# A change to a kernel

A Trainium2 kernel in Tile for eight cores. Each change is traced through the code before it is run; then its result is given, and at the end why.

## The reference

~~~python
import numpy as np
import jax
import jax.numpy as jnp
def _softmax(x, axis=-1):
    return jax.nn.softmax(x, axis=axis)
def _gelu(x):
    return jax.nn.gelu(x, approximate=True)
def _silu(x):
    return jax.nn.silu(x)
def _sigmoid(x):
    return jax.nn.sigmoid(x)
def _layernorm(x, axis=-1, eps=1e-05):
    m = jnp.mean(x, axis=axis, keepdims=True)
    v = jnp.var(x, axis=axis, keepdims=True)
    return (x - m) / jnp.sqrt(v + eps)
def _scatter_add(tgt, idx, src, axis=0):
    return tgt.at[idx].add(src)
def _segment_sum(src, seg, n):
    return jax.ops.segment_sum(src, seg, n)
kernel_name = 'mk_pixart_resid_d1_seqx_r4_3f8715'
def setup_float32(seed: int=0):
    np.random.seed(seed)
    _w = jnp.asarray
    def _rec_inputs():
        import jax
        import jax.numpy as jnp
        _rk = jax.random.key(0)
        x = -0.0002928 + 1 * jax.random.normal(jax.random.fold_in(_rk, 1), (16, 128, 256), jnp.float32)
        _lenS = 128 - jax.random.randint(jax.random.fold_in(_rk, 7), (16,), 0, max(1, 128 // 4) + 1, jnp.int32)
        _lenS2 = 128 - jax.random.randint(jax.random.fold_in(_rk, 8), (16,), 0, max(1, 128 // 4) + 1, jnp.int32)
        _ctx_1024P = jax.random.normal(jax.random.fold_in(_rk, 11), (16, 16, 256), jnp.float32)
        _ctx_1024c = jax.random.dirichlet(jax.random.fold_in(_rk, 511), 0.3 * jnp.ones((16,), jnp.float32), (16, 128))
        _ctx_1024t = jnp.einsum('bsk,bkd->bsd', _ctx_1024c, _ctx_1024P)
        _ctx_1024t = _ctx_1024t * jax.lax.rsqrt(jnp.mean(jnp.square(_ctx_1024t)) + 1e-12) * 0.953939
        ctx_1024 = -1.39393e-06 + 0.999914 * (_ctx_1024t + 0.3 * jax.random.normal(jax.random.fold_in(_rk, 611), (16, 128, 256), jnp.float32))
        condB_tau = jax.random.uniform(jax.random.fold_in(_rk, 12), (16,), jnp.float32, 0.0, 1.23395)
        fside_BxS2_0 = -0.00205293 + 0.99739 * jax.random.normal(jax.random.fold_in(_rk, 13), (16, 128), jnp.float32)
        return (x, ctx_1024, condB_tau, fside_BxS2_0)
    x, ctx_1024, condB_tau, fside_BxS2_0 = _rec_inputs()
    def _L0_xcond_setup():
        import jax, jax.numpy as jnp
        import numpy as np
        B, S, D, H = (2, 512, 256, 16)
        DK = D // H
        def _split_heads(x):
            b, s, _ = x.shape
            return x.reshape(b, s, H, DK).transpose(0, 2, 1, 3)
        key = jax.random.key(0)
        ks = jax.random.split(key, 14)
        inp = {'query': jax.random.normal(ks[0], (B, S, D), jnp.float32), 'key': jax.random.normal(ks[1], (B, S, D), jnp.float32), 'value': jax.random.normal(ks[2], (B, S, D), jnp.float32), 'tau': jax.random.uniform(ks[3], (B, 1), jnp.float32, 0.5, 1.5), 'delta': jax.random.normal(ks[4], (B, S), jnp.float32)}
        sc = 1.0 / np.sqrt(D)
        for i, name in enumerate(['q', 'k', 'v', 'o']):
            inp[f'W{name}'] = jax.random.normal(ks[5 + 2 * i], (D, D), jnp.float32) * sc
            inp[f'b{name}'] = jax.random.normal(ks[6 + 2 * i], (D,), jnp.float32) * 0.01
        return inp
    _L0_xcond_all = _L0_xcond_setup()
    _L0_xcond_in = {k: v for k, v in _L0_xcond_all.items() if k in ('Wq', 'bq', 'Wk', 'bk', 'Wv', 'bv', 'Wo', 'bo')}
    del _L0_xcond_all
    def _L0_ffn_setup():
        import jax, jax.numpy as jnp
        import numpy as np
        E = 8
        K = 2
        D = 256
        P = 1024
        key = jax.random.key(0)
        ks = jax.random.split(key, 8)
        s = lambda fan_in: 1.0 / np.sqrt(fan_in)
        x = jax.random.normal(ks[0], (2, 512, D), dtype=jnp.float32)
        W1 = jax.random.normal(ks[1], (E, D, P), dtype=jnp.float32) * s(D)
        b1 = jax.random.normal(ks[2], (E, P), dtype=jnp.float32) * 0.01
        W2 = jax.random.normal(ks[3], (E, P, D), dtype=jnp.float32) * s(P)
        b2 = jax.random.normal(ks[4], (E, D), dtype=jnp.float32) * 0.01
        Wr = jax.random.normal(ks[5], (D, E), dtype=jnp.float32) * s(D)
        br = jax.random.normal(ks[6], (E,), dtype=jnp.float32) * 0.01
        return {'x': x, 'W1': W1, 'b1': b1, 'W2': W2, 'b2': b2, 'Wr': Wr, 'br': br}
    _L0_ffn_all = _L0_ffn_setup()
    _L0_ffn_in = {k: v for k, v in _L0_ffn_all.items() if k in ('W1', 'b1', 'W2', 'b2', 'Wr', 'br')}
    del _L0_ffn_all
    return {'x': x, 'ctx_1024': ctx_1024, 'condB_tau': condB_tau, 'fside_BxS2_0': fside_BxS2_0, 'L0_xcond_Wq': _L0_xcond_in['Wq'], 'L0_xcond_bq': _L0_xcond_in['bq'], 'L0_xcond_Wk': _L0_xcond_in['Wk'], 'L0_xcond_bk': _L0_xcond_in['bk'], 'L0_xcond_Wv': _L0_xcond_in['Wv'], 'L0_xcond_bv': _L0_xcond_in['bv'], 'L0_xcond_Wo': _L0_xcond_in['Wo'], 'L0_xcond_bo': _L0_xcond_in['bo'], 'L0_ffn_W1': _L0_ffn_in['W1'], 'L0_ffn_b1': _L0_ffn_in['b1'], 'L0_ffn_W2': _L0_ffn_in['W2'], 'L0_ffn_b2': _L0_ffn_in['b2'], 'L0_ffn_Wr': _L0_ffn_in['Wr'], 'L0_ffn_br': _L0_ffn_in['br']}
def reference_float32(x, ctx_1024, condB_tau, fside_BxS2_0, L0_xcond_Wq, L0_xcond_bq, L0_xcond_Wk, L0_xcond_bk, L0_xcond_Wv, L0_xcond_bv, L0_xcond_Wo, L0_xcond_bo, L0_ffn_W1, L0_ffn_b1, L0_ffn_W2, L0_ffn_b2, L0_ffn_Wr, L0_ffn_br):
    import jax
    import jax.numpy as jnp
    def _L0_xcond_ref(query, key, value, tau, delta, Wq, bq, Wk, bk, Wv, bv, Wo, bo):
        import jax, jax.numpy as jnp
        import numpy as np
        B, S, D, H = (2, 512, 256, 16)
        DK = D // H
        def _split_heads(x):
            b, s, _ = x.shape
            return x.reshape(b, s, H, DK).transpose(0, 2, 1, 3)
        q = _split_heads(query @ Wq.T + bq)
        k = _split_heads(key @ Wk.T + bk)
        v = _split_heads(value @ Wv.T + bv)
        scores = jnp.einsum('bhqd,bhkd->bhqk', q, k)
        scores = scores * tau[:, :, None, None] + delta[:, None, None, :]
        scores = scores / jnp.sqrt(jnp.asarray(DK, scores.dtype))
        p_attn = jax.nn.softmax(scores, axis=-1)
        x = jnp.einsum('bhqk,bhkd->bhqd', p_attn, v)
        x = x.transpose(0, 2, 1, 3).reshape(query.shape[0], -1, H * DK)
        return x @ Wo.T + bo
    def _L0_ffn_ref(x, W1, b1, W2, b2, Wr, br):
        import jax, jax.numpy as jnp
        import numpy as np
        E = 8
        K = 2
        D = 256
        P = 1024
        B, S, _ = x.shape
        xf = x.reshape(B * S, D)
        scores = xf @ Wr + br
        _, top_idx = jax.lax.top_k(scores, K)
        mask = jax.nn.one_hot(top_idx, E, dtype=scores.dtype).sum(-2) > 0
        router_weights = jax.nn.softmax(jnp.where(mask, scores, -jnp.inf), axis=-1)
        h = jax.nn.gelu(jnp.einsum('td,edp->etp', xf, W1) + b1[:, None, :])
        y = jnp.einsum('etp,epd->etd', h, W2) + b2[:, None, :]
        out = jnp.einsum('te,etd->td', router_weights, y)
        return out.reshape(B, S, D)
    x = x + _L0_xcond_ref(_layernorm(x, axis=-1), ctx_1024, ctx_1024, condB_tau[:, None], fside_BxS2_0, L0_xcond_Wq, L0_xcond_bq, L0_xcond_Wk, L0_xcond_bk, L0_xcond_Wv, L0_xcond_bv, L0_xcond_Wo, L0_xcond_bo)
    x = x + _L0_ffn_ref(_layernorm(x, axis=-1), L0_ffn_W1, L0_ffn_b1, L0_ffn_W2, L0_ffn_b2, L0_ffn_Wr, L0_ffn_br)
    return x
_drawn_inputs = setup_float32
def setup_float32(seed=0):
    import zlib
    import numpy as np
    out = dict(_drawn_inputs(seed))
    spreads = {}
    factors = {'L0_xcond_bq': 7.725, 'L0_xcond_bk': 8.0, 'L0_ffn_b1': 8.0, 'L0_ffn_b2': 8.0}
    for name, (base, spread) in spreads.items():
        noise = np.random.default_rng([zlib.crc32(name.encode()), seed]).standard_normal(out[name].shape)
        drawn = base * np.exp(spread * noise) if base else spread * noise
        out[name] = jnp.asarray(drawn.astype(out[name].dtype))
    for name, factor in factors.items():
        out[name] = (out[name] * factor).astype(out[name].dtype)
    return out
def setup_inputs():
    return {k: jnp.asarray(v).astype(jnp.bfloat16) for k, v in setup_float32(0).items()}
def reference(**inputs):
    out = reference_float32(**{k: v.astype(jnp.float32) for k, v in inputs.items()})
    return jax.tree.map(lambda v: v.astype(jnp.bfloat16), out)
~~~

## The kernel

This version passes the check below.

~~~python
import concourse.bass as bass
from concourse import mybir
from concourse.libnrt import PhysicalAddress, get_dma_mask_from_physical, logical_to_physical_core_id
BF = mybir.dt.bfloat16
F32 = mybir.dt.float32
F16 = mybir.dt.float16
I32 = mybir.dt.int32
U32 = mybir.dt.uint32
AF = mybir.ActivationFunctionType
OP = mybir.AluOpType
AX = mybir.AxisListType
ET = mybir.EngineType
def input_shard_spec():
    c = ("core_a", "core_b", "hbm")
    return {
        "x": (c, None, None),
        "ctx_1024": (c, None, None),
        "condB_tau": (c,),
        "fside_BxS2_0": (c, None),
    }
def kernel(tc, ins, outs):
    nc = tc.nc
    with (
        tc.sbuf_pool(name="const", bufs=1) as cp,
        tc.sbuf_pool(name="work", bufs=2) as wp,
        tc.tile_pool(name="ps", bufs=1, space=bass.MemoryType.PSUM) as pp,
        tc.manual_schedule(engines={ET.PE, ET.DVE, ET.Activation, ET.Pool, ET.SP}),
    ):
        body(tc, nc, ins, outs[0], cp, wp, pp)
def body(tc, nc, ins, out, cp, wp, pp):
    nbuf = {"A": 2, "B": 3, "C": 2, "D": 1}
    def psum(tag, shape, dt=F32):
        return pp.tile(shape, dt, name="ps" + tag, tag=tag, bufs=nbuf[tag])
    def sb(name, shape, dt=BF):
        return cp.tile(shape, dt, name=name)
    vcopy = nc.vector.tensor_copy
    acopy = nc.scalar.copy
    mm = nc.tensor.matmul
    def zero(eng, ap):
        eng.memset(ap.bitcast(U32), 0)
    x, ctx = sb("x", [128, 2, 256]), sb("ctx", [128, 2, 256])
    W = {n: sb("W" + n, [128, 2, 256]) for n in "qkvo"}
    def loadw(eng, n):
        eng.dma_start(out=W[n][:], in_=ins["L0_xcond_W" + n][:, :].rearrange("(t p) i -> p t i", p=128))
    ones = sb("ones", [128, 128])
    nc.gpsimd.memset(ones[:], 1.0)
    ident = sb("ident", [128, 128])
    nc.gpsimd.affine_select(out=ident[:], in_=ones[:], pattern=[[1, 128]], compare_op=OP.is_equal, fill=0.0, base=0, channel_multiplier=-1)
    warm = sb("warm", [128, 512])
    zero(nc.vector, warm[:])
    aug = sb("aug", [128, 2, 16, 32])
    augr = sb("augr", [128, 2, 2, 128])
    dl = sb("dl", [2, 2, 128])
    bop = sb("bop", [128, 256])
    zero(nc.gpsimd, aug[:])
    zero(nc.vector, dl[:])
    zero(nc.vector, bop[:])
    tau = sb("tau", [128, 2])
    bvb = sb("bvb", [128, 256])
    nc.sync.dma_start(out=x[:], in_=ins["x"][:, :, :].rearrange("b s d -> s b d"))
    nc.scalar.dma_start(out=ctx[:], in_=ins["ctx_1024"][:, :, :].rearrange("b s d -> s b d"))
    loadw(nc.sync, "k")
    nc.scalar.preload_act_table_set("natural_log_exp_and_others")
    loadw(nc.sync, "q")
    nc.sync.dma_start(out=tau[:], in_=ins["condB_tau"][:].unsqueeze(0).broadcast_to([128, 2]))
    nc.sync.dma_start(out=dl[1:2], in_=ins["fside_BxS2_0"][:, :].unsqueeze(0))
    nc.sync.dma_start(out=aug[0:1, 0, :, 0:16], in_=ins["L0_xcond_bq"][:].rearrange("(o h c) -> o h c", o=1, c=16))
    nc.sync.dma_start(out=aug[0:1, 1, :, 0:16], in_=ins["L0_xcond_bk"][:].rearrange("(o h c) -> o h c", o=1, c=16))
    loadw(nc.sync, "v")
    nc.sync.dma_start(out=bvb[:], in_=ins["L0_xcond_bv"][:].unsqueeze(0).broadcast_to([128, 256]))
    loadw(nc.sync, "o")
    nc.sync.dma_start(out=bop[0:1, :], in_=ins["L0_xcond_bo"][:].unsqueeze(0))
    wkT = sb("wkT", [128, 2, 16, 32])
    wqT = sb("wqT", [128, 2, 16, 32])
    zero(nc.vector, augr[:])
    nc.vector.memset(augr[0:2], 1.0)
    eps = sb("eps", [128, 1], F32)
    nc.vector.memset(eps[:], 1e-5)
    nc.gpsimd.memset(aug[0:2, :, :, 16:17], 1.0)
    nc.gpsimd.memset(aug[0:1, :, :, 16:17], 0.0)
    zero(nc.gpsimd, wkT[:])
    zero(nc.gpsimd, wqT[:])
    nc.gpsimd.tensor_scalar(augr[0:2, 1], dl[:], 0.25, None, OP.mult)
    nc.gpsimd.memset(augr[0:1, 1], 1.0)
    nc.gpsimd.tensor_scalar(augr[0:1, 0], tau[0:1, :].unsqueeze(2).broadcast_to([1, 2, 128]), 0.25, None, OP.mult)
    msp = sb("msp", [128, 8, 128])
    zero(nc.gpsimd, msp[:])
    nsel = sb("nsel", [128, 4, 128])
    nc.gpsimd.memset(nsel[:], -1.0)
    nc.gpsimd.affine_select(out=nsel[:], in_=nsel[:], pattern=[[1, 4], [0, 128]], compare_op=OP.is_equal, fill=0.0, base=0, channel_multiplier=-1)
    va = sb("va", [128, 2, 16, 17])
    for b in range(2):
        nc.gpsimd.memset(va[:, b, :, 16:17], 1.0)
    wr = sb("wr", [128, 2, 8])
    nc.gpsimd.dma_start(out=wr[:], in_=ins["L0_ffn_Wr"][:, :].rearrange("(t p) e -> p t e", p=128))
    brb = sb("brb", [128, 8])
    nc.gpsimd.dma_start(out=brb[:], in_=ins["L0_ffn_br"][:].unsqueeze(0).broadcast_to([128, 8]))
    b1r = sb("b1r", [128, 128])
    zero(nc.gpsimd, b1r[64:128])
    nc.gpsimd.dma_start(out=b1r[0:64], in_=ins["L0_ffn_b1"][:, :].rearrange("e (j p) -> (e j) p", p=128))
    b2 = sb("b2", [8, 256])
    nc.gpsimd.dma_start(out=b2[:], in_=ins["L0_ffn_b2"][:, :])
    land = [sb(f"land{b}", [128, 7, 256]) for b in range(2)]
    w1, w2 = [], []
    for e in range(8):
        a = sb(f"w1_{e}", [128, 2, 1024])
        nc.sync.dma_start(out=a[:], in_=ins["L0_ffn_W1"][e].rearrange("(k p) n -> p k n", p=128))
        w1.append(a)
        b = sb(f"w2_{e}", [128, 8, 256])
        nc.sync.dma_start(out=b[:], in_=ins["L0_ffn_W2"][e].rearrange("(j p) d -> p j d", p=128))
        w2.append(b)
    def const_regs(eng, vals):
        r = {}
        for v in vals:
            r[v] = eng.alloc_register(f"c{v}")
            eng.reg_mov(r[v], v)
        return r
    cT = const_regs(nc.tensor, (1, 2, 256))
    cA = const_regs(nc.scalar, (1, 2, 256))
    cV = const_regs(nc.vector, (1, 2, 256))
    pw_ = psum("C", [128, 512])
    for i in range(6):
        mm(pw_[:], lhsT=warm[:, 0:128], rhs=warm[:], start=True, stop=True)
    mv1 = sb("mv1", [128, 2, 2], F32)
    lv1 = sb("lv1", [128, 2], F32)
    rs1 = sb("rs1", [128, 2], F32)
    rt1 = sb("rt1", [128, 2], F32)
    xs = sb("xs", [128, 2, 256])
    for b in range(2):
        st = wp.tile([128, 6], F32, name="st")
        nc.vector.bn_stats(st[:], x[:, b, :])
        nc.vector.bn_aggr(mv1[:, b, :], st[:])
    nc.scalar.activation(lv1[:], mv1[:, :, 1], AF.Ln, bias=eps[:])
    nc.scalar.activation(rs1[:], lv1[:], AF.Exp, scale=-0.5)
    ctxT, xsT = sb("ctxT", [128, 2, 256]), sb("xsT", [128, 2, 256])
    wvT, woT = sb("wvT", [128, 2, 256]), sb("woT", [128, 2, 256])
    def transp(src, tag):
        ps = psum(tag, [128, 2, 256], BF)
        for kt in range(2):
            for t in range(2):
                nc.tensor.transpose(ps[:, kt, t * 128 : (t + 1) * 128], src[:, t, kt * 128 : (kt + 1) * 128], ident[:])
        return ps
    def pad(dst, ps, cpy):
        for kt in range(2):
            cpy(out=dst[:, kt, :, 0:16], in_=ps[:, kt, :].rearrange("p (h c) -> p h c", c=16))
    p_ctx = transp(ctx, "A")
    p_wk = transp(W["k"], "B")
    p_wq = transp(W["q"], "B")
    vcopy(out=ctxT[:], in_=p_ctx[:])
    pad(wkT, p_wk, acopy)
    nc.vector.scalar_tensor_tensor(rt1[:], rs1[:], 0.25, tau[:], OP.mult, OP.mult)
    for b in range(2):
        nc.vector.tensor_scalar(xs[:, b, :], x[:, b, :], mv1[:, b, 0:1], rt1[:, b : b + 1], OP.subtract, OP.mult)
    pad(wqT, p_wq, acopy)
    qt, kt_ = sb("qt", [128, 4, 256]), sb("kt", [128, 4, 256])
    def proj(i, wT, src, dst, o2, tag, cpy):
        ps = psum(tag, [128, 2, 256])
        for o in range(2):
            sl = slice((o2 * 2 + o) * 4, (o2 * 2 + o) * 4 + 4)
            mm(ps[:, o, :], lhsT=aug[:, i, sl, :], rhs=augr[:, i], start=True, stop=False)
            for k in range(2):
                mm(ps[:, o, :], lhsT=wT[:, k, sl, :], rhs=src[:, k, :], start=False, stop=(k == 1))
        cpy(out=dst[:, o2 * 2 : o2 * 2 + 2, :], in_=ps[:])
    p_wv = transp(W["v"], "A")
    proj(1, wkT, ctxT, kt_, 0, "B", acopy)
    p_xs = transp(xs, "D")
    vcopy(out=xsT[:], in_=p_xs[:])
    proj(1, wkT, ctxT, kt_, 1, "B", vcopy)
    acopy(out=wvT[:], in_=p_wv[:])
    proj(0, wqT, xsT, qt, 0, "B", vcopy)
    proj(0, wqT, xsT, qt, 1, "B", acopy)
    for t in land:
        zero(nc.gpsimd, t[:])
    tri = sb("tri", [128, 128])
    nc.gpsimd.affine_select(out=tri[:], in_=ones[:], pattern=[[1, 128]], compare_op=OP.is_ge, fill=0.0, base=0, channel_multiplier=-1)
    iota8 = sb("iota8", [128, 8], F32)
    nc.gpsimd.iota(iota8[:], pattern=[[1, 8]], base=0, channel_multiplier=0, allow_small_or_imprecise_dtypes=True)
    iota256 = sb("iota256", [128, 256])
    nc.gpsimd.iota(iota256[:], pattern=[[1, 256]], base=1, channel_multiplier=0, allow_small_or_imprecise_dtypes=True)
    iota512 = sb("iota512", [128, 512], F16)
    nc.gpsimd.iota(iota512[:], pattern=[[1, 512]], base=1, channel_multiplier=0, allow_small_or_imprecise_dtypes=True)
    row0 = sb("row0", [128, 128])
    zero(nc.gpsimd, row0[:])
    nc.gpsimd.memset(row0[0:1], 1.0)
    o256 = sb("o256", [128, 128])
    nc.gpsimd.memset(o256[:], 1.0 / 256.0)
    groups = [(b, j) for b in range(2) for j in range(4)]
    S, T, PO, PT, MT = {}, {}, {}, {}, {}
    def score(g, tag, l, r, dct):
        b, j = groups[g]
        ps = psum(tag, [128, 4, 128])
        rows = slice(32 * j, 32 * j + 32)
        tb = slice(b * 128, b * 128 + 128)
        for o in range(4):
            mm(ps[:, o, :], lhsT=l[rows, o, tb], rhs=r[rows, o, tb], start=(o == 0), stop=(o == 3), skip_group_check=True)
        dct[g] = ps
    def scores(g):
        score(g, "B", qt, kt_, S)
    def scoresT(g):
        score(g, "A", kt_, qt, T)
    def rowmax(g):
        with nc.allow_low_precision(reason="row max in bf16"):
            nc.vector.tensor_reduce(out=msp[:, g, 0:4], in_=S[g][:], axis=AX.X, op=OP.max)
    def turnmax(g):
        ps = psum("D", [128, 128])
        mm(ps[:], lhsT=msp[:, g, :], rhs=ident[:], start=True, stop=True)
        mt = wp.tile([128, 128], BF, name="mt", bufs=2)
        acopy(out=mt[:], in_=ps[:])
        MT[g] = mt
    def submax(g):
        for o in range(4):
            mm(T[g][:, o, :], lhsT=nsel[:, o, :], rhs=MT[g][:], start=False, stop=True, skip_group_check=True)
        pt = wp.tile([128, 4, 128], BF, name="pt", bufs=3)
        nc.scalar.activation(pt[:], T[g][:], AF.Exp)
        PT[g] = pt
    def pv(g):
        b, j = groups[g]
        if j == 0:
            PO[b] = psum("C", [128, 16, 17])
        for o in range(4):
            h = o * 4 + j
            mm(PO[b][:, h, :], lhsT=PT[g][:, o, :], rhs=va[:, b, h, :], start=True, stop=True)
    x2 = sb("x2", [128, 2, 256], F32)
    x2T = sb("x2T", [128, 2, 2, 128], F32)
    mv2 = sb("mv2", [128, 2, 2], F32)
    lv2 = sb("lv2", [128, 2], F32)
    rs2 = sb("rs2", [128, 2], F32)
    xl = sb("xl", [128, 2, 256])
    lg = sb("lg", [128, 2, 8], F32)
    mx = sb("mx", [128, 2, 8], F32)
    ix = sb("ix", [128, 2, 8], U32)
    AT, PR, PX = {}, {}, {}
    ATT = {}
    def norm(b):
        po = PO[b]
        rec = wp.tile([128, 16], F32, name="rec")
        nc.vector.reciprocal(rec[:], po[:, :, 16])
        at = wp.tile([128, 256], BF, name="at")
        nc.vector.tensor_tensor(at[:].rearrange("p (h c) -> p h c", c=16), po[:, :, 0:16], rec[:].unsqueeze(2).broadcast_to([128, 16, 16]), OP.mult)
        pt_ = psum("D", [128, 2, 128], BF)
        for k in range(2):
            nc.tensor.transpose(pt_[:, k, :], at[:, k * 128 : k * 128 + 128], ident[:])
        AT[b] = pt_
    def outproj0(b):
        pr = psum("A", [128, 256])
        mm(pr[:], lhsT=row0[:], rhs=bop[:], start=True, stop=False)
        mm(pr[:], lhsT=ident[:], rhs=x[:, b, :], start=False, stop=False)
        PR[b] = pr
    def turn(b):
        atT = wp.tile([128, 2, 128], BF, name="atT")
        vcopy(out=atT[:], in_=AT[b][:])
        ATT[b] = atT
    def outproj(b):
        for k in range(2):
            mm(PR[b][:], lhsT=ATT[b][:, k, :], rhs=woT[:, k, :], start=False, stop=(k == 1))
    def wide(b):
        px = psum("B", [128, 2, 128])
        for d in range(2):
            ds_ = slice(d * 128, d * 128 + 128)
            mm(px[:, d, :], lhsT=bop[:, ds_], rhs=row0[:], start=True, stop=False)
            mm(px[:, d, :], lhsT=x[:, b, ds_], rhs=ident[:], start=False, stop=False)
            for k in range(2):
                mm(px[:, d, :], lhsT=woT[:, k, ds_], rhs=ATT[b][:, k, :], start=False, stop=(k == 1))
        acopy(out=x2T[:, b], in_=px[:])
    def stats2(b):
        st = wp.tile([128, 6], F32, name="st")
        nc.vector.bn_stats(st[:], PR[b][:])
        nc.vector.bn_aggr(mv2[:, b, :], st[:])
        nc.scalar.activation(lv2[:, b : b + 1], mv2[:, b, 1:2], AF.Ln, bias=eps[:])
        nc.scalar.activation(rs2[:, b : b + 1], lv2[:, b : b + 1], AF.Exp, scale=-0.5)
    def logits_mm(b):
        pl = psum("B", [128, 8])
        for k in range(2):
            mm(pl[:], lhsT=x2T[:, b, k, :], rhs=wrc[:, k, :], start=(k == 0), stop=(k == 1))
        return pl
    def logits(b, pl):
        nc.vector.scalar_tensor_tensor(lg[:, b, :], pl[:], rs2[:, b : b + 1], brb[:], OP.mult, OP.add)
        nc.vector.max(mx[:, b, :], lg[:, b, :])
        nc.vector.max_index(ix[:, b, :], mx[:, b, :], lg[:, b, :])
    def ln2(b):
        nc.vector.tensor_scalar(xl[:, b, :], PR[b][:], mv2[:, b, 0:1], rs2[:, b : b + 1], OP.subtract, OP.mult)
    for b in range(2):
        ps = psum("C", [128, 256])
        for k in range(2):
            mm(ps[:], lhsT=ctxT[:, k, b * 128 : b * 128 + 128], rhs=wvT[:, k, :], start=(k == 0), stop=(k == 1))
        nc.vector.tensor_tensor(va[:, b, :, 0:16], ps[:].rearrange("p (h c) -> p h c", c=16), bvb[:].rearrange("p (h c) -> p h c", c=16), OP.add)
    for g in range(3):
        scores(g)
    scoresT(0)
    rowmax(0)
    p_wo = transp(W["o"], "A")
    turnmax(0)
    pm = psum("D", [128, 2, 8])
    for k in range(2):
        mm(pm[:, 0, :], lhsT=o256[:], rhs=wr[:, k, :], start=(k == 0), stop=(k == 1))
    wrc = sb("wrc", [128, 2, 8], F32)
    nc.vector.tensor_tensor(wrc[:], wr[:], pm[:, 0:1, :].broadcast_to([128, 2, 8]), OP.subtract)
    pb = psum("C", [128, 2, 8], BF)
    for k in range(2):
        nc.tensor.transpose(pb[:, k, :], b2[:, k * 128 : k * 128 + 128], ident[0:8, 0:8])
    b2T = sb("b2T", [128, 2, 8], F32)
    acopy(out=b2T[:], in_=pb[:])
    rowmax(1)
    for g in range(8):
        if g + 2 < 8:
            rowmax(g + 2)
        if g + 1 < 8:
            turnmax(g + 1)
        submax(g)
        if g == 0:
            acopy(out=woT[:], in_=p_wo[:])
        if g == 7:
            norm(0)
        if g >= 1:
            pv(g - 1)
        if g + 1 < 8:
            scoresT(g + 1)
        if g + 3 < 8:
            scores(g + 3)
    pv(7)
    outproj0(0)
    turn(0)
    outproj(0)
    norm(1)
    stats2(0)
    wide(0)
    outproj0(1)
    turn(1)
    outproj(1)
    wide(1)
    pl0 = logits_mm(0)
    stats2(1)
    pl1 = logits_mm(1)
    logits(0, pl0)
    ln2(0)
    logits(1, pl1)
    for b in range(2):
        acopy(out=x2[:, b, :], in_=PR[b][:])
    pwarm = psum("C", [128, 512])
    for i in range(2):
        mm(pwarm[:], lhsT=warm[:, 0:128], rhs=warm[:], start=True, stop=True)
    hot = sb("hot", [128, 2, 2, 2, 8])
    hs = sb("hs", [128, 2, 2, 8])
    io_b = iota8[:].unsqueeze(1).unsqueeze(1).broadcast_to([128, 2, 2, 8])
    ix_b = ix[:, :, 0:2].unsqueeze(3).broadcast_to([128, 2, 2, 8])
    nc.vector.tensor_tensor(hot[:, :, :, 0, :], io_b, ix_b, OP.is_equal)
    nc.vector.tensor_tensor(hs[:, :, 0], hot[:, :, 0, 0], hot[:, :, 1, 0], OP.add)
    ln2(1)
    nc.vector.tensor_tensor(hot[:, :, :, 1, :], io_b, ix_b, OP.is_gt)
    dd = sb("dd", [128, 2], F32)
    nc.vector.tensor_tensor(dd[:], mx[:, :, 1], mx[:, :, 0], OP.subtract)
    ex = sb("ex", [128, 2], F32)
    nc.scalar.activation(ex[:], dd[:], AF.Exp)
    junk = sb("junk", [128, 1], F32)
    nc.scalar.activation(junk[:], eps[:], AF.Gelu_apprx_tanh)
    pc = psum("B", [128, 4, 8])
    mm(pc[:, 2, :], lhsT=ones[:], rhs=hs[:, 0, 0], start=True, stop=False)
    mm(pc[:, 2, :], lhsT=ones[:], rhs=hs[:, 1, 0], start=False, stop=True)
    mm(pc[:, 0, :], lhsT=tri[:], rhs=hs[:, 0, 0], start=True, stop=True)
    mm(pc[:, 1, :], lhsT=tri[:], rhs=hs[:, 1, 0], start=True, stop=False)
    mm(pc[:, 1, :], lhsT=ones[:], rhs=hs[:, 0, 0], start=False, stop=True)
    ci = sb("ci", [1, 16], I32)
    nc.vector.tensor_scalar(ci[:, 0:8], pc[0:1, 2, :], 1.0, None, OP.max)
    posm = sb("posm", [128, 2, 8], F32)
    nc.vector.tensor_tensor(posm[:], pc[:, 0:2, :], hs[:, :, 0, :], OP.mult)
    why = "counts and prefix sums of 256 tokens' two experts each"
    def load(engs, lo, hi, mn, mxv):
        _, v = nc.values_load_multi_w_load_instructions(
            ci[0:1, lo:hi], engines=engs, min_val=mn, max_val=mxv, skip_runtime_bounds_check_because=why)
        return v
    for i in range(3):
        mm(pwarm[:], lhsT=warm[:, 0:128], rhs=warm[:], start=True, stop=True)
    cnt = load([ET.PE, ET.Activation], 0, 8, 1, 256)
    t1 = [nc.tensor.shape_register(3 * e) for e in range(8)]
    tb_ = [nc.tensor.shape_register(3 * e + 1) for e in range(8)]
    t2 = [nc.tensor.shape_register(3 * e + 2) for e in range(8)]
    a2 = [nc.scalar.shape_register(e) for e in range(8)]
    v1 = [nc.vector.shape_register(2 * e) for e in range(8)]
    v2 = [nc.vector.shape_register(2 * e + 1) for e in range(8)]
    def s1(c, n):
        return [(c[1], n), (c[1], c[1]), (c[1], c[1]), (c[1], c[1])]
    def s2(c, n):
        return [(c[1], n), (c[256], c[2]), (c[1], c[1]), (c[1], c[1])]
    def sbc(c, n):
        return [(0, n), (c[1], c[2]), (c[1], c[1]), (c[1], c[1])]
    pgm = sb("pgm", [128, 8, 2, 256])
    def onehot(e, engs):
        for b, eng in enumerate(engs):
            eng.tensor_scalar(pgm[:, e, b, :], iota256[:], posm[:, b, e : e + 1], None, OP.is_equal)
    yb = [sb(f"yb{i}", [128, 2, 256]) for i in range(2)]
    for t in yb:
        zero(nc.gpsimd, t[:])
    ys = sb("ys", [128, 2, 768])
    XG, H = {}, {}
    def gather(e):
        nc.tensor.move_shape([t1[e], tb_[e], t2[e]], [s1(cT, cnt[e]), sbc(cT, cnt[e]), s2(cT, cnt[e])])
        px = psum("A", [128, 2, 256])
        for k in range(2):
            for b in range(2):
                mm(px[:, k, :].shape_from_register(t1[e]), lhsT=xl[:, b, k * 128 : k * 128 + 128],
                   rhs=pgm[:, e, b, :].shape_from_register(t1[e]), start=(b == 0), stop=(b == 1))
        nc.vector.move_shape([v1[e], v2[e]], [s1(cV, cntV[e]), s2(cV, cntV[e])])
        xg = wp.tile([128, 2, 256], BF, name="xg", bufs=3)
        vcopy(out=xg[:].shape_from_register(v2[e]), in_=px[:].shape_from_register(v2[e]))
        XG[e] = xg
    def mlp1(e):
        nc.scalar.move_shape([a2[e]], [s2(cA, cnt[e])])
        h = wp.tile([128, 8, 256], BF, name="h")
        xg = XG[e]
        for j2 in range(4):
            ps = psum("BBBD"[j2], [128, 2, 256])
            c = e * 8 + j2 * 2
            mm(ps[:].shape_from_register(t2[e]), lhsT=b1r[:],
               rhs=ident[:, c : c + 2].unsqueeze(2).broadcast_to([128, 2, 256]).shape_from_register(tb_[e]),
               start=True, stop=False, skip_group_check=True)
            for jj in range(2):
                j = j2 * 2 + jj
                for k in range(2):
                    mm(ps[:, jj, :].shape_from_register(t1[e]), lhsT=w1[e][:, k, j * 128 : j * 128 + 128],
                       rhs=xg[:, k, :].shape_from_register(t1[e]), start=False, stop=(k == 1), skip_group_check=True)
            nc.scalar.activation(h[:, j2 * 2 : j2 * 2 + 2, :].shape_from_register(a2[e]), ps[:].shape_from_register(a2[e]), AF.Gelu_apprx_tanh)
        H[e] = h
    def mlp2(e):
        py = psum("C", [128, 2, 256])
        h = H[e]
        for dt in range(2):
            for j in range(8):
                mm(py[:, dt, :].shape_from_register(t1[e]), lhsT=w2[e][:, j, dt * 128 : dt * 128 + 128],
                   rhs=h[:, j, :].shape_from_register(t1[e]), start=(j == 0), stop=(j == 7))
        for dt in range(2):
            nc.vector.tensor_scalar(yb[e % 2][:, dt, :].shape_from_register(v1[e]), py[:, dt, :].shape_from_register(v1[e]), b2T[:, dt, e : e + 1], None, OP.add)
        vcopy(out=ys[:, :, bass.ds(off[e], 256)], in_=yb[e % 2][:])
    wts = sb("wts", [128, 2, 2], F32)
    pw = sb("pw", [128, 2, 512])
    sw = sb("sw", [128, 4, 2, 128])
    def weights():
        cpos = sb("cpos", [128, 2, 8], F32)
        nc.vector.tensor_tensor(cpos[:], pc[:, 0:2, 0:8], offs[:].unsqueeze(1).broadcast_to([128, 2, 8]), OP.add)
        sp4 = sb("sp4", [128, 2, 2, 8], F32)
        nc.vector.tensor_tensor(sp4[:], hot[:, :, :, 0, :], cpos[:].unsqueeze(2).broadcast_to([128, 2, 2, 8]), OP.mult)
        sp = sb("sp", [128, 2, 2], F32)
        nc.vector.tensor_reduce(out=sp[:], in_=sp4[:], axis=AX.X, op=OP.add)
        nc.vector.tensor_scalar(dd[:], ex[:], 1.0, None, OP.add)
        nc.vector.reciprocal(wts[:, :, 0], dd[:])
        nc.vector.tensor_tensor(wts[:, :, 1], ex[:], wts[:, :, 0], OP.mult)
        return sp
    def weighted(b, sp):
        pa_ = wp.tile([128, 512], BF, name="pwa")
        pb_ = wp.tile([128, 512], BF, name="pwb")
        nc.vector.tensor_scalar(pa_[:], iota512[:], sp[:, b, 0:1], wts[:, b, 0:1], OP.is_equal, OP.mult)
        nc.vector.tensor_scalar(pb_[:], iota512[:], sp[:, b, 1:2], wts[:, b, 1:2], OP.is_equal, OP.mult)
        nc.vector.tensor_tensor(pw[:, b, :], pa_[:], pb_[:], OP.add)
    def turn_weights(c2):
        pt2 = psum("A", [128, 2, 2, 128], BF)
        for c in range(2):
            for b in range(2):
                i = c2 * 2 + c
                nc.tensor.transpose(pt2[:, c, b, :], pw[:, b, i * 128 : i * 128 + 128], ident[:])
        vcopy(out=sw[:, c2 * 2 : c2 * 2 + 2], in_=pt2[:])
    VV, VP = (nc.vector, nc.vector), (nc.vector, nc.gpsimd)
    onehot(0, VV)
    onehot(1, VV)
    cntV = load([ET.DVE], 0, 8, 1, 256)
    gather(0)
    nc.vector.tensor_tensor(hs[:, :, 1], hot[:, :, 0, 1], hot[:, :, 1, 1], OP.add)
    for b in range(2):
        mm(pc[:, 3, :], lhsT=ones[:], rhs=hs[:, b, 1], start=(b == 0), stop=(b == 1))
    gather(1)
    vcopy(out=ci[:, 8:16], in_=pc[0:1, 3, :])
    offs = sb("offs", [128, 8], F32)
    vcopy(out=offs[:], in_=pc[:, 3, :])
    sp = weights()
    off = load([ET.DVE], 8, 16, 0, 512)
    onehot(2, VP)
    mlp1(0)
    for e in range(1, 8):
        if e < 7:
            gather(e + 1)
        if e < 6:
            onehot(e + 2, VP)
        mlp1(e)
        if e in (2, 3):
            weighted(e - 2, sp)
        if e in (5, 6):
            turn_weights(e - 5)
        mlp2(e - 1)
    mlp2(7)
    yr = sb("yr", [128, 4, 256])
    for c2 in range(2):
        pt2 = psum("AB"[c2], [128, 2, 2, 128], BF)
        for c in range(2):
            for dt in range(2):
                i = c2 * 2 + c
                nc.tensor.transpose(pt2[:, c, dt, :], ys[:, dt, i * 128 : i * 128 + 128], ident[:])
        (vcopy if c2 else acopy)(out=yr[:, c2 * 2 : c2 * 2 + 2], in_=pt2[:].rearrange("p c t f -> p c (t f)"))
    ob = [sb(f"ob{b}", [128, 256]) for b in range(2)]
    for b in range(2):
        po = psum("C", [128, 256])
        for c in range(4):
            mm(po[:], lhsT=sw[:, c, b, :], rhs=yr[:, c, :], start=(c == 0), stop=(c == 3))
        nc.vector.tensor_tensor(ob[b][:], po[:], x2[:, b, :], OP.add)
    with tc.collective(replica_groups=[list(range(8))], shared_outs=[t[:] for t in land], sems=2) as cc:
        for arm in tc.SwitchCoreId([ET.Pool]):
            rank = arm.logical % 8
            phys = [logical_to_physical_core_id(arm.logical - rank + r, arm.node_id_4, trn_type="TRN2") for r in range(8)]
            if rank == 0:
                cc.wait_entry_barrier(synchronizes=[t[:] for t in land])
                total = sum(bin(get_dma_mask_from_physical(phys[r], phys[0])).count("1") for r in range(1, 8))
                for b in range(2):
                    cc.wait_inc(cc.sems[b], total, acquire=[land[b][:]])
            else:
                pa = PhysicalAddress.from_phys(phys[0], node_id=arm.node_id_4)
                mask = get_dma_mask_from_physical(phys[rank], phys[0])
                for b in range(2):
                    cc.remote_dma(land[b][:, rank - 1, :], ob[b][:], remote_sem=cc.sems[b], pid=pa.pnc, routing_id=pa.rid, dma_engine_mask=mask)
    od = out[:, :, :].rearrange("(r b) s d -> b s r d", b=2)
    for b in range(2):
        nc.sync.dma_start(out=od[b, :, 0, :], in_=ob[b][:])
    for b in range(2):
        nc.sync.dma_start(out=od[b, :, 1:8, :], in_=land[b][:])
~~~

## The check

Each version is built for the chip and then run in the instruction-level simulator with its race detector on. The run must end, and the outputs must be finite and agree with the reference within bounds. A version can fail by a data race, a semaphore race, a deadlock, NaN or inf, wrong values, a read of memory that it has not written, or a refusal by the build. The simulator fills memory that was never written with NaN and refuses most reads of bytes that still belong to an earlier tile. Tile gives a tile its slot at its first write; tiles of one tag take their slots in the order in which the code first writes them, while other ready work may be reordered; a deadlock over slots is found when the kernel is built.

## Change 1, to the kernel above

~~~diff
--- before.py
+++ after.py
@@ -28,7 +28,7 @@
     ):
         body(tc, nc, ins, outs[0], cp, wp, pp)
 def body(tc, nc, ins, out, cp, wp, pp):
-    nbuf = {"A": 2, "B": 3, "C": 2, "D": 1}
+    nbuf = {"A": 3, "B": 3, "C": 2}
     def psum(tag, shape, dt=F32):
         return pp.tile(shape, dt, name="ps" + tag, tag=tag, bufs=nbuf[tag])
     def sb(name, shape, dt=BF):
@@ -52,9 +52,8 @@
     augr = sb("augr", [128, 2, 2, 128])
     dl = sb("dl", [2, 2, 128])
     bop = sb("bop", [128, 256])
-    zero(nc.gpsimd, aug[:])
-    zero(nc.vector, dl[:])
-    zero(nc.vector, bop[:])
+    nc.vector.memset(dl[:], 4.0)
+    zero(nc.vector, aug[:])
     tau = sb("tau", [128, 2])
     bvb = sb("bvb", [128, 256])
     nc.sync.dma_start(out=x[:], in_=ins["x"][:, :, :].rearrange("b s d -> s b d"))
@@ -64,8 +63,8 @@
     loadw(nc.sync, "q")
     nc.sync.dma_start(out=tau[:], in_=ins["condB_tau"][:].unsqueeze(0).broadcast_to([128, 2]))
     nc.sync.dma_start(out=dl[1:2], in_=ins["fside_BxS2_0"][:, :].unsqueeze(0))
+    nc.sync.dma_start(out=aug[0:1, 1, :, 0:16], in_=ins["L0_xcond_bk"][:].rearrange("(o h c) -> o h c", o=1, c=16))
     nc.sync.dma_start(out=aug[0:1, 0, :, 0:16], in_=ins["L0_xcond_bq"][:].rearrange("(o h c) -> o h c", o=1, c=16))
-    nc.sync.dma_start(out=aug[0:1, 1, :, 0:16], in_=ins["L0_xcond_bk"][:].rearrange("(o h c) -> o h c", o=1, c=16))
     loadw(nc.sync, "v")
     nc.sync.dma_start(out=bvb[:], in_=ins["L0_xcond_bv"][:].unsqueeze(0).broadcast_to([128, 256]))
     loadw(nc.sync, "o")
@@ -74,32 +73,35 @@
     wqT = sb("wqT", [128, 2, 16, 32])
     zero(nc.vector, augr[:])
     nc.vector.memset(augr[0:2], 1.0)
+    zero(nc.vector, bop[:])
     eps = sb("eps", [128, 1], F32)
     nc.vector.memset(eps[:], 1e-5)
-    nc.gpsimd.memset(aug[0:2, :, :, 16:17], 1.0)
-    nc.gpsimd.memset(aug[0:1, :, :, 16:17], 0.0)
-    zero(nc.gpsimd, wkT[:])
-    zero(nc.gpsimd, wqT[:])
-    nc.gpsimd.tensor_scalar(augr[0:2, 1], dl[:], 0.25, None, OP.mult)
-    nc.gpsimd.memset(augr[0:1, 1], 1.0)
-    nc.gpsimd.tensor_scalar(augr[0:1, 0], tau[0:1, :].unsqueeze(2).broadcast_to([1, 2, 128]), 0.25, None, OP.mult)
-    msp = sb("msp", [128, 8, 128])
-    zero(nc.gpsimd, msp[:])
-    nsel = sb("nsel", [128, 4, 128])
-    nc.gpsimd.memset(nsel[:], -1.0)
-    nc.gpsimd.affine_select(out=nsel[:], in_=nsel[:], pattern=[[1, 4], [0, 128]], compare_op=OP.is_equal, fill=0.0, base=0, channel_multiplier=-1)
-    va = sb("va", [128, 2, 16, 17])
-    for b in range(2):
-        nc.gpsimd.memset(va[:, b, :, 16:17], 1.0)
+    o256 = sb("o256", [128, 128])
+    nc.vector.memset(o256[:], 1.0 / 256.0)
+    nc.vector.memset(aug[0:2, :, :, 16:17], 1.0)
+    nc.vector.memset(aug[0:1, :, :, 16:17], 0.0)
     wr = sb("wr", [128, 2, 8])
     nc.gpsimd.dma_start(out=wr[:], in_=ins["L0_ffn_Wr"][:, :].rearrange("(t p) e -> p t e", p=128))
     brb = sb("brb", [128, 8])
     nc.gpsimd.dma_start(out=brb[:], in_=ins["L0_ffn_br"][:].unsqueeze(0).broadcast_to([128, 8]))
     b1r = sb("b1r", [128, 128])
-    zero(nc.gpsimd, b1r[64:128])
+    zero(nc.gpsimd, wkT[:])
+    zero(nc.gpsimd, wqT[:])
     nc.gpsimd.dma_start(out=b1r[0:64], in_=ins["L0_ffn_b1"][:, :].rearrange("e (j p) -> (e j) p", p=128))
     b2 = sb("b2", [8, 256])
     nc.gpsimd.dma_start(out=b2[:], in_=ins["L0_ffn_b2"][:, :])
+    zero(nc.gpsimd, b1r[64:128])
+    msp = sb("msp", [128, 8, 128])
+    zero(nc.gpsimd, msp[:])
+    va = sb("va", [128, 2, 16, 17])
+    for b in range(2):
+        nc.gpsimd.memset(va[:, b, :, 16:17], 1.0)
+    nones = sb("nones", [128, 4, 128])
+    nc.gpsimd.memset(nones[:], -1.0)
+    nsel = sb("nsel", [128, 4, 128])
+    for j in range(4):
+        r = slice(32 * j, 32 * j + 32)
+        nc.gpsimd.affine_select(out=nsel[r], in_=nones[r], pattern=[[1, 4], [0, 128]], compare_op=OP.is_equal, fill=0.0, base=0, channel_multiplier=-1)
     land = [sb(f"land{b}", [128, 7, 256]) for b in range(2)]
     w1, w2 = [], []
     for e in range(8):
@@ -147,11 +149,13 @@
     p_wk = transp(W["k"], "B")
     p_wq = transp(W["q"], "B")
     vcopy(out=ctxT[:], in_=p_ctx[:])
+    nc.scalar.activation(augr[0:2, 1], dl[:], AF.Copy, scale=0.25)
     pad(wkT, p_wk, acopy)
     nc.vector.scalar_tensor_tensor(rt1[:], rs1[:], 0.25, tau[:], OP.mult, OP.mult)
     for b in range(2):
         nc.vector.tensor_scalar(xs[:, b, :], x[:, b, :], mv1[:, b, 0:1], rt1[:, b : b + 1], OP.subtract, OP.mult)
     pad(wqT, p_wq, acopy)
+    nc.scalar.activation(augr[0:1, 0], tau[0:1, :].unsqueeze(2).broadcast_to([1, 2, 128]), AF.Copy, scale=0.25)
     qt, kt_ = sb("qt", [128, 4, 256]), sb("kt", [128, 4, 256])
     def proj(i, wT, src, dst, o2, tag, cpy):
         ps = psum(tag, [128, 2, 256])
@@ -163,14 +167,14 @@
         cpy(out=dst[:, o2 * 2 : o2 * 2 + 2, :], in_=ps[:])
     p_wv = transp(W["v"], "A")
     proj(1, wkT, ctxT, kt_, 0, "B", acopy)
-    p_xs = transp(xs, "D")
+    p_xs = transp(xs, "A")
     vcopy(out=xsT[:], in_=p_xs[:])
     proj(1, wkT, ctxT, kt_, 1, "B", vcopy)
-    acopy(out=wvT[:], in_=p_wv[:])
+    vcopy(out=wvT[:], in_=p_wv[:])
     proj(0, wqT, xsT, qt, 0, "B", vcopy)
     proj(0, wqT, xsT, qt, 1, "B", acopy)
-    for t in land:
-        zero(nc.gpsimd, t[:])
+    p_wo = transp(W["o"], "A")
+    acopy(out=woT[:], in_=p_wo[:])
     tri = sb("tri", [128, 128])
     nc.gpsimd.affine_select(out=tri[:], in_=ones[:], pattern=[[1, 128]], compare_op=OP.is_ge, fill=0.0, base=0, channel_multiplier=-1)
     iota8 = sb("iota8", [128, 8], F32)
@@ -182,44 +186,59 @@
     row0 = sb("row0", [128, 128])
     zero(nc.gpsimd, row0[:])
     nc.gpsimd.memset(row0[0:1], 1.0)
-    o256 = sb("o256", [128, 128])
-    nc.gpsimd.memset(o256[:], 1.0 / 256.0)
+    for t in land:
+        zero(nc.gpsimd, t[:])
     groups = [(b, j) for b in range(2) for j in range(4)]
     S, T, PO, PT, MT = {}, {}, {}, {}, {}
-    def score(g, tag, l, r, dct):
+    def scores(dsts):
+        tiles = []
+        for g, tag in dsts:
+            ps = psum(tag, [128, 4, 128])
+            (T if tag == "A" else S)[g] = ps
+            tiles.append(ps)
+        for o in range(4):
+            for (g, tag), ps in zip(dsts, tiles):
+                b, j = groups[g]
+                l, r = (kt_, qt) if tag == "A" else (qt, kt_)
+                rows = slice(32 * j, 32 * j + 32)
+                tb = slice(b * 128, b * 128 + 128)
+                mm(ps[:, o, :], lhsT=l[rows, o, tb], rhs=r[rows, o, tb], start=(o == 0), stop=(o == 3), skip_group_check=True)
+    def rowmax(g):
+        j = groups[g][1]
+        with nc.allow_low_precision(reason="row max in bf16"):
+            nc.vector.tensor_reduce(out=msp[:, g, 32 * j : 32 * j + 4], in_=S[g][:], axis=AX.X, op=OP.max)
+    def turnmax(g):
         b, j = groups[g]
-        ps = psum(tag, [128, 4, 128])
-        rows = slice(32 * j, 32 * j + 32)
-        tb = slice(b * 128, b * 128 + 128)
+        ps = PO[1 - b][:, 272:400]
+        r = slice(32 * j, 32 * j + 32)
+        mm(ps, lhsT=msp[:, g, :], rhs=ident[:], start=True, stop=True)
+        mt = wp.tile([128, 128], BF, name="mt", bufs=2)
+        acopy(out=mt[r, :], in_=ps[r, :])
+        MT[g] = mt
+    def submax(g, more):
+        tiles = []
+        for g2, tag in more:
+            ps = psum(tag, [128, 4, 128])
+            (T if tag == "A" else S)[g2] = ps
+            tiles.append(ps)
+        j = groups[g][1]
+        r = slice(32 * j, 32 * j + 32)
         for o in range(4):
-            mm(ps[:, o, :], lhsT=l[rows, o, tb], rhs=r[rows, o, tb], start=(o == 0), stop=(o == 3), skip_group_check=True)
-        dct[g] = ps
-    def scores(g):
-        score(g, "B", qt, kt_, S)
-    def scoresT(g):
-        score(g, "A", kt_, qt, T)
-    def rowmax(g):
-        with nc.allow_low_precision(reason="row max in bf16"):
-            nc.vector.tensor_reduce(out=msp[:, g, 0:4], in_=S[g][:], axis=AX.X, op=OP.max)
-    def turnmax(g):
-        ps = psum("D", [128, 128])
-        mm(ps[:], lhsT=msp[:, g, :], rhs=ident[:], start=True, stop=True)
-        mt = wp.tile([128, 128], BF, name="mt", bufs=2)
-        acopy(out=mt[:], in_=ps[:])
-        MT[g] = mt
-    def submax(g):
-        for o in range(4):
-            mm(T[g][:, o, :], lhsT=nsel[:, o, :], rhs=MT[g][:], start=False, stop=True, skip_group_check=True)
+            mm(T[g][:, o, :], lhsT=nsel[r, o, :], rhs=MT[g][r, :], start=False, stop=True, skip_group_check=True)
+            for (g2, tag), ps in zip(more, tiles):
+                b2_, j2 = groups[g2]
+                l, rr = (kt_, qt) if tag == "A" else (qt, kt_)
+                rows = slice(32 * j2, 32 * j2 + 32)
+                tb = slice(b2_ * 128, b2_ * 128 + 128)
+                mm(ps[:, o, :], lhsT=l[rows, o, tb], rhs=rr[rows, o, tb], start=(o == 0), stop=(o == 3), skip_group_check=True)
         pt = wp.tile([128, 4, 128], BF, name="pt", bufs=3)
         nc.scalar.activation(pt[:], T[g][:], AF.Exp)
         PT[g] = pt
     def pv(g):
         b, j = groups[g]
-        if j == 0:
-            PO[b] = psum("C", [128, 16, 17])
         for o in range(4):
             h = o * 4 + j
-            mm(PO[b][:, h, :], lhsT=PT[g][:, o, :], rhs=va[:, b, h, :], start=True, stop=True)
+            mm(PO[b][:, h * 17 : h * 17 + 17], lhsT=PT[g][:, o, :], rhs=va[:, b, h, :], start=True, stop=True)
     x2 = sb("x2", [128, 2, 256], F32)
     x2T = sb("x2T", [128, 2, 2, 128], F32)
     mv2 = sb("mv2", [128, 2, 2], F32)
@@ -232,12 +251,12 @@
     AT, PR, PX = {}, {}, {}
     ATT = {}
     def norm(b):
-        po = PO[b]
+        po = PO[b][:, 0:272].rearrange("p (h c) -> p h c", c=17)
         rec = wp.tile([128, 16], F32, name="rec")
         nc.vector.reciprocal(rec[:], po[:, :, 16])
         at = wp.tile([128, 256], BF, name="at")
         nc.vector.tensor_tensor(at[:].rearrange("p (h c) -> p h c", c=16), po[:, :, 0:16], rec[:].unsqueeze(2).broadcast_to([128, 16, 16]), OP.mult)
-        pt_ = psum("D", [128, 2, 128], BF)
+        pt_ = psum("B", [128, 2, 128], BF)
         for k in range(2):
             nc.tensor.transpose(pt_[:, k, :], at[:, k * 128 : k * 128 + 128], ident[:])
         AT[b] = pt_
@@ -284,39 +303,38 @@
         for k in range(2):
             mm(ps[:], lhsT=ctxT[:, k, b * 128 : b * 128 + 128], rhs=wvT[:, k, :], start=(k == 0), stop=(k == 1))
         nc.vector.tensor_tensor(va[:, b, :, 0:16], ps[:].rearrange("p (h c) -> p h c", c=16), bvb[:].rearrange("p (h c) -> p h c", c=16), OP.add)
-    for g in range(3):
-        scores(g)
-    scoresT(0)
-    rowmax(0)
-    p_wo = transp(W["o"], "A")
-    turnmax(0)
-    pm = psum("D", [128, 2, 8])
+    pm = psum("A", [128, 2, 8])
     for k in range(2):
         mm(pm[:, 0, :], lhsT=o256[:], rhs=wr[:, k, :], start=(k == 0), stop=(k == 1))
     wrc = sb("wrc", [128, 2, 8], F32)
     nc.vector.tensor_tensor(wrc[:], wr[:], pm[:, 0:1, :].broadcast_to([128, 2, 8]), OP.subtract)
-    pb = psum("C", [128, 2, 8], BF)
+    pb = psum("A", [128, 2, 8], BF)
     for k in range(2):
         nc.tensor.transpose(pb[:, k, :], b2[:, k * 128 : k * 128 + 128], ident[0:8, 0:8])
     b2T = sb("b2T", [128, 2, 8], F32)
     acopy(out=b2T[:], in_=pb[:])
+    for b in range(2):
+        PO[b] = psum("C", [128, 512])
+    scores([(0, "B"), (1, "B"), (2, "B")])
+    scores([(0, "A"), (1, "A")])
+    rowmax(0)
+    turnmax(0)
     rowmax(1)
     for g in range(8):
         if g + 2 < 8:
             rowmax(g + 2)
         if g + 1 < 8:
             turnmax(g + 1)
-        submax(g)
-        if g == 0:
-            acopy(out=woT[:], in_=p_wo[:])
+        more = []
+        if g + 2 < 8:
+            more.append((g + 2, "A"))
+        if g + 3 < 8:
+            more.append((g + 3, "B"))
+        submax(g, more)
         if g == 7:
             norm(0)
         if g >= 1:
             pv(g - 1)
-        if g + 1 < 8:
-            scoresT(g + 1)
-        if g + 3 < 8:
-            scores(g + 3)
     pv(7)
     outproj0(0)
     turn(0)
@@ -408,7 +426,7 @@
         h = wp.tile([128, 8, 256], BF, name="h")
         xg = XG[e]
         for j2 in range(4):
-            ps = psum("BBBD"[j2], [128, 2, 256])
+            ps = psum("BBBA"[j2], [128, 2, 256])
             c = e * 8 + j2 * 2
             mm(ps[:].shape_from_register(t2[e]), lhsT=b1r[:],
                rhs=ident[:, c : c + 2].unsqueeze(2).broadcast_to([128, 2, 256]).shape_from_register(tb_[e]),
~~~

### Trace

1. Hunks in order.
   - `nbuf`: D goes, A becomes 3, so 3+3+2 = 8 banks.
   - `dl` is filled with 4.0 instead of zero. `aug` is zeroed on Vector. The early `zero(nc.vector, bop[:])` goes.
   - The `bk` load is placed before the `bq` load.
   - `zero(nc.vector, bop[:])` reappears after the `augr` memsets. `o256` and the `aug` column 16 memsets go to Vector. Pool work is reordered. `nones` is new and `nsel` is built per quadrant.
   - Two ScalarE Copy activations fill `augr`.
   - `p_xs` uses tag A, `wvT` is copied by Vector, and `p_wo` comes early.
   - The `land` zeros come later.
   - `scores`, `rowmax`, `turnmax`, `submax` and `pv` are rewritten, with `PO` as [128, 512] tiles.
   - `norm` uses tag B, and `pm` and `pb` use tag A.
   - The main loop is restructured.
   - The fourth MLP tile uses tag A.

2. `augr` and `dl`. Does row 0 of `augr[:, 1]` still hold 1.0? `nc.vector.memset(dl[:], 4.0)` precedes the load into `dl[1:2]`. Then `activation(augr[0:2, 1], dl[:], AF.Copy, scale=0.25)` gives 1.0 in row 0 and delta/4 in row 1. `augr[0:1, 0]` gets tau/4 before `proj(0, ...)`, and row 1 there keeps 1.0. The first `proj(1, ...)` reads only `augr[:, 1]`, which is written above it. Both shapes are [.., 2, 128]. The values are unchanged.

3. `aug`. The zero precedes both bias loads, which write columns 0:16. The later memsets touch column 16 only: 1.0 on rows 0:2, then 0.0 on row 0. Nothing overlaps the loads.

4. `bop`. Does the zero still precede the load? In the earlier text `zero(nc.vector, bop[:])` stood before all loads. It is now below `nc.vector.memset(augr[0:2], 1.0)`. That line follows `wkT` and `wqT`, which follow `nc.sync.dma_start(out=bop[0:1, :], in_=ins["L0_xcond_bo"]...)`. So the load is traced first and the zero second, and the zero covers `bop[:]`, row 0 included. Dependencies follow the written order, so Vector waits for the load and then clears row 0. No later line writes `bop`. The overlap is ordered, so it is no race. It leaves all 256 values of `bo` at zero.

5. Readers of `bop`. `outproj0` does `mm(pr[:], lhsT=row0[:], rhs=bop[:], start=True...)` and `wide` does `mm(px[:, d, :], lhsT=bop[:, ds_], rhs=row0[:], ...)`. Both now add 0. So `x2`, the layernorm input and the router logits all lack `bo`. Everything stays finite.

6. Size of that loss. `bo` is 0.01 times a normal, and `factors` does not scale it. The direct shift is about 0.01 on outputs of order 1, near a bf16 step. The router sees it too: logits move by about 0.01, and a gap between second and third expert of that size exists for roughly one token in a hundred. Such a token takes another expert and changes by tenths. The scaled biases are `bq`, `bk`, `b1` and `b2`, while `bo` stays at its drawn size. This may mean that its absence already shows, but the bounds are not printed.

7. `nsel`. `pattern=[[1, 4], [0, 128]]` with multiplier -1 keeps -1.0 where o equals the channel number. For j = 1 the operand is partitions 32:64. If channels count from the operand's start, `nsel[32+o, o, :]` is -1. The Trainium skill does not say which origin is used; the code needs the local one. `rowmax` writes `msp[:, g, 32*j : 32*j+4]`, and the product with `ident` puts the maxima on rows 32j..32j+3. That matches the local reading.

8. Partial `mt`. `acopy(out=mt[r, :], in_=ps[r, :])` writes 32 rows, and `submax` reads `MT[g][r, :]` only. No unwritten row is read.

9. Row tiles. g = 0 writes T0 with rows 0:32 while `more` writes T2 and S3 with rows 64:96 and 96:128. Could different row tiles meet in one bank? Each tile is its own bank, and T[g]'s scores and its subtraction use the same rows 32j. For g = 5, `more` is [(7, "A")]; for g = 7 it is empty. Distinct banks hold throughout.

10. `has_written`. Within T[g], only o = 0 has start, and o = 1..3 land on cleared bits. The later `start=False` products add over set bits. The interleaved products go to other banks.

11. Sharing `PO`. `turnmax(0)` writes `PO[1][:, 272:400]`; `turnmax(4)`, in trip g = 3, writes `PO[0][:, 272:400]` while columns 0:272 hold `pv` results. Start clears bits, not data, as the PSUM page of the Trainium skill states, and every `pv` product has start and stop, so no sum is lost. ScalarE reading 272:400 beside a `pv` write is a same-bank pair of engines within one tile, which Tile serializes.

12. Slots of A: `p_ctx`, `p_wv`, `p_xs`, `p_wo`, `pm`, `pb`, T0, T1, T2, and so on. T3 in `submax(1)` waits for exp(0), whose inputs are all issued in `submax(0)`. PR0 and PR1 take the slots of T5 and T6, and `px` of `gather(0)` takes that of T7. `mlp1(0)`'s A tile takes PR1's slot after the `x2` copy. No backward wait appears.

13. Slots of B: S3 needs `rowmax(0)` and S4 needs `rowmax(1)`, both issued earlier. At g = 7 S5..S7 have been reduced, so `norm(0)` finds a slot. AT0, AT1, px0, px1, pl0, pl1 and `pc` each follow a release by `turn`, a copy or `logits`. In C, PO[1] is first written by `turnmax(0)` and PO[0] by `pv(0)`; two slots suffice and `pwarm` follows `norm`.

14. Remaining places. The `b1r` load and its zero cover disjoint rows. `land` is zeroed before the collective. `nones` adds 1 KiB per partition. Copying `wvT` on Vector reads PSUM legally.

15. Weighing. The one certain fault is step 4: the output bias is erased, with no race and no refusal. The likeliest outcome is wrong values, amplified by routing changes. The doubt is whether a 0.01 bias exceeds the bounds, which would otherwise let the version pass. The origin of the channel count in step 7 is a smaller doubt with the same kind of failure.

Verdict before the run: it gives wrong values (chance of passing: 30 in 100).

### Result

The version gave wrong values.

~~~text
AssertionError: relative error 3.059789e-02 > 2e-2
assert 0.030597886875843562 < 0.02
~~~

## Trying a fix

Step 4 found this fault: the relative error 3.059789e-02 against 2e-2 is what the lost `bo` leaves, directly and through routing. The repair must put `zero(nc.vector, bop[:])` before the load into `bop[0:1, :]`; it stays on Vector, after the zero of `aug`. No other printed zero follows its load.

~~~diff
--- before.py
+++ after.py
@@ -55,4 +55,5 @@
     nc.vector.memset(dl[:], 4.0)
     zero(nc.vector, aug[:])
+    zero(nc.vector, bop[:])
     tau = sb("tau", [128, 2])
     bvb = sb("bvb", [128, 256])
@@ -74,5 +75,4 @@
     zero(nc.vector, augr[:])
     nc.vector.memset(augr[0:2], 1.0)
-    zero(nc.vector, bop[:])
     eps = sb("eps", [128, 1], F32)
     nc.vector.memset(eps[:], 1e-5)
~~~

With the zero written first, the load into row 0 waits for it and `bo` reaches `outproj0` and `wide`. No tile, bank or semaphore is added, and nothing reads `bop` earlier. The remaining risk is a second numerical fault behind the first, such as in the rewritten `nsel` or `augr`. A missing maximum subtraction would cancel in the softmax unless the exponent overflowed, so that risk weighs little. Chance of passing: 91 in 100.

The patched version passed the check.

The run confirms that `zero(nc.vector, bop[:])` before the load cures the fault; the patched version was not run on a chip. "No other printed zero follows its load" is false: `zero(nc.gpsimd, b1r[64:128])` follows the load into `b1r[0:64]`, on other rows. The patch gives up only the zero's late place, so the `bo` load waits for it again. No run shows which origin `nsel` uses.

## Why change 1 failed

The rule comes from the code, with Tile's ordering of dependent writes: of two writes to the same bytes the one written later stays, so a zero of the whole tile must be written before the load into part of it. The unchanged kernel was protected by that early position. A chip would be harmed as well, since the program itself erases the bias (not run). How much of the error is the direct shift and how much is changed routing is not printed.

The trace in hindsight. The trace's verdict was right, and by the true cause: step 4 decided it by comparing the places of the load and the zero, and step 5 followed the loss to its readers.

Step 13 is false in "each follow a release by `turn`, a copy or `logits`". With three B slots, AT0, AT1 and px0 take the slots of S5, S6 and S7, released by `rowmax`; px1 and pl0 follow `turn`, pl1 and `pc` follow copies, and none follows `logits`.

Step 12 is false in "whose inputs are all issued in `submax(0)`": T0's score products and `turnmax(0)` are issued before the loop.

Step 6's 0.01 is in the code, but its one token in a hundred and its change by tenths are guesses. The two runs together settle its doubt about the bounds. The patched version keeps step 7's `nsel` build, but that does not settle which origin is used. The product with `nsel` subtracts one value per query from all its keys, and the softmax cancels that value unless an exponential overflows. With the other origin `nsel` would be zero for j > 0 and the subtraction would only be lost there. So step 7's "the code needs the local one" holds for the subtraction and not for the output, and step 15's "with the same kind of failure" is unsupported.

To carry over. When a change moves a whole-tile memset among setup lines, check that it still stands before every DMA into part of that tile: an ordered overwrite raises no race and silently erases the loaded data.
